# A change to a kernel

A Trainium2 kernel in Tile for eight cores. Each change is traced through the code before it is run; then its result is given, and at the end why.

## The inputs

From the reference program:

~~~python
kernel_name = 'mk_seq_preln_d1_jaxref_r2_464dff'
~~~

The reference program's inputs, by name, type and shape, before any split over the cores:

~~~text
L0_attn_x: bfloat16 [8, 1024, 512]
L0_attn_Wd_q_w: bfloat16 [512, 256]
L0_attn_Wd_q_b: bfloat16 [256]
L0_attn_Wu_q_w: bfloat16 [256, 512]
L0_attn_Wu_q_b: bfloat16 [512]
L0_attn_Wq_r_w: bfloat16 [256, 512]
L0_attn_Wq_r_b: bfloat16 [512]
L0_attn_Wk_r_w: bfloat16 [512, 512]
L0_attn_Wk_r_b: bfloat16 [512]
L0_attn_Wd_kv_w: bfloat16 [512, 256]
L0_attn_Wd_kv_b: bfloat16 [256]
L0_attn_Wu_k_w: bfloat16 [256, 512]
L0_attn_Wu_k_b: bfloat16 [512]
L0_attn_Wu_v_w: bfloat16 [256, 512]
L0_attn_Wu_v_b: bfloat16 [512]
L0_attn_Wo_w: bfloat16 [512, 512]
L0_attn_Wo_b: bfloat16 [512]
L0_ffn_W_r: bfloat16 [512, 512]
L0_ffn_W_k: bfloat16 [512, 512]
L0_ffn_W_v: bfloat16 [512, 512]
L0_ffn_mu_r: bfloat16 [512]
L0_ffn_mu_k: bfloat16 [512]
~~~

## The kernel

This version passes the check below. Parts that the changes do not touch are left out, as marked.

~~~python
import numpy as np
from concourse import mybir
BF = mybir.dt.bfloat16
F16 = mybir.dt.float16
F32 = mybir.dt.float32
I32 = mybir.dt.int32
AF = mybir.ActivationFunctionType
OP = mybir.AluOpType
AX = mybir.AxisListType
S, D, H, DH = 1024, 512, 16, 32
NT = S // 128
SCALE = float(1.0 / np.sqrt(528.0))
EPS = 1e-5
ALPHA = 3.6
SQRT_MAGIC = 0x1FBD1DF5
CHUNKS = [(0, 256), (256, 256), (512, 256), (768, 128), (896, 128)]
GROUPS = [1, 2, 3, 0]
FL = 16
RC_MAX, RC_MIN = 1e30, 1e-33
def input_shard_spec():
    return {"L0_attn_x": (("core_a", "core_b", "hbm"), None, None)}
def _tables():
    pos = np.arange(S, dtype=np.float32)[:, None]
# ... lines 24 to 34 left out
    fold = np.zeros((128, 2, 128), np.float32)
# ... lines 36 to 43 left out
    return tab, fold, ind, np.eye(128, dtype=np.float32)
def kernel(tc, ins, outs):
    nc = tc.nc
    out = outs[0]
    I = lambda n: ins["L0_attn_" + n]
    npdt = lambda d: mybir.dt.np(d)
    tab, fold, ind, eye = _tables()
# ... lines 51 to 55 left out
    with (
        tc.sbuf_pool(name="const", bufs=1) as cp,
        tc.sbuf_pool(name="act", bufs=1) as ap,
        tc.sbuf_pool(name="work", bufs=2) as wp,
        tc.sbuf_pool(name="pexp", bufs=7) as pexp,
        tc.psum_pool(name="pss", bufs=2) as pss,
        tc.psum_pool(name="psa", bufs=2) as psa,
        tc.psum_pool(name="psx", bufs=2) as psx,
    ):
        x_sb = ap.tile([128, NT, D], BF, name="x_sb")
        xv = I("x")[0].rearrange("(t p) d -> p t d", p=128)
        def xload(t, n):
            nc.sync.dma_start(out=x_sb[:, t:t + n, :], in_=xv[:, t:t + n, :])
        def cload(shape, dt, src, name, eng=None):
            t = cp.tile(shape, dt, name=name)
            (eng or nc.sync).dma_start(out=t[:], in_=src)
            return t
        def wload(name, kt, n, eng=None):
            return cload([128, kt, n], BF, I(name).rearrange("(k p) n -> p k n", p=128), "w_" + name, eng)
        def bload(ap_, n, name, eng=None):
            return cload([128, n], BF, ap_.rearrange("(k p) -> p k", p=128), "b_" + name, eng)
        def tload(src, kt, name, eng):
            w = cp.tile([128, kt, 512], BF, name=name)
            for k in range(kt):
                eng.dma_start_transpose(w[:, k, :], src[:, k * 128:(k + 1) * 128])
            return w
        xload(0, 2)
        wdkvT = tload(I("Wd_kv_w"), 2, "wdkvT", nc.scalar)
        eyeh = cload([128, 128], F16, eyeh_d[:, :], "eyeh")
        wukv = cp.tile([128, 4, 512], BF, name="wukv")
# ... lines 86 to 89 left out
        wkr = cp.tile([128, 4, 512], BF, name="wkr")
# ... lines 91 to 95 left out
        wuqr = cp.tile([128, 4, 512], BF, name="wuqr")
# ... lines 97 to 107 left out
        wo = wload("Wo_w", 4, 512)
# ... lines 109 to 115 left out
        onecol = cp.tile([128, 1], BF, name="onecol")
        nc.gpsimd.memset(onecol[:], 1.0)
        mhalf = cp.tile([128, 8], F32, name="mhalf")
        nc.gpsimd.memset(mhalf[:], -0.5)
        tiny = cp.tile([128, 8], F32, name="tiny")
        nc.gpsimd.memset(tiny[:], 0.0)
        nc.scalar.activation(tiny[:], tiny[:], AF.Exp)
        q_aug = ap.tile([128, 8, S], F16, name="q_aug")
        k_aug = ap.tile([128, 8, S], F16, name="k_aug")
        neg2 = float(np.array([-1.0, -1.0], np.float16).view(np.float32)[0])
        def aug_init(g, eng):
            for a in range(2):
                r0 = 64 * a + 32
                eng.memset(q_aug[r0:r0 + 32, 2 * g:2 * g + 2, :].bitcast(F32), 0.0)
                eng.memset(k_aug[r0:r0 + 32, 2 * g:2 * g + 2, :].bitcast(F32), neg2)
        onerow = cp.tile([1, 512], F16, name="onerow")
        v_aug = ap.tile([128, NT, H, 33], F16, name="v_aug")
        xnT = ap.tile([128, 4, S], F16, name="xnT", tag="ev0")
        xb = x_sb[:].bitcast(F16)
        xn2T = ap.tile([128, 4, 16 + S], F16, name="xn2T")
        rcall = ap.tile([128, 128], F32, name="rcall")
        wqS = cp.tile([128, 2, 512], F16, name="wqS")
        ctall = ap.tile([128, 4, S], F16, name="ctall", tag="ev1")
        ctq, ckv = ctall[:, 0:2, :], ctall[:, 2:4, :]
        wkE = cp.tile([128, 4, 512], F16, name="wkE")
        scn = [0]
        def scratch(shape=(128, 512), dt=F32):
            scn[0] += 1
            pool, tag = ((pss, "sc"), (psx, "px"), (psx, "px"), (pss, "sc"), (psx, "px"), (psa, "av"))[scn[0] % 5]
            return pool.tile(list(shape), dt, name="scr", tag=tag)
        lazy = [False]
        def steps(f):
            def call(*a, **k):
                it = f(*a, **k)
                if lazy[0]:
                    return it
                while True:
                    try:
                        next(it)
                    except StopIteration as e:
                        return e.value
            return call
        C512 = 0.262
        GA = GROUPS[0]
        @steps
        def fold(g, pre=False):
            p = (scratch() if pre else misc()).rearrange("p (c n) -> p c n", c=4)
            cs = slice(g * 128, g * 128 + 128)
            for c in range(4):
                for j in range(2):
                    nc.tensor.matmul(p[:, c, :], wdkvT[:, j, c * 128:(c + 1) * 128], wuk[:, j, cs], start=(j == 0), stop=False)
                nc.tensor.matmul(p[:, c, :], eyeb[:], wkr[:, c, cs], start=False, stop=True)
                yield 0.2
            if pre:
                nc.scalar.copy(wkE[:, :, cs], p[:])
            else:
                nc.vector.tensor_copy(wkE[:, :, cs], p[:])
        mv = ap.tile([128, NT, 2], F32, name="mv")
        ve1 = ap.tile([128, NT], F32, name="ve1")
        rs1 = ap.tile([128, NT], F32, name="rs1")
        def ln_stats(t, n):
            for u in range(t, t + n):
                st = wp.tile([128, 6], F32, name="st")
                nc.vector.bn_stats(st[:], x_sb[:, u, :])
                nc.vector.bn_aggr(mv[:, u, :], st[:])
            nc.vector.tensor_scalar_add(ve1[:, t:t + n], mv[:, t:t + n, 1], EPS)
            nc.gpsimd.tensor_tensor(rs1[:, t:t + n], ve1[:, t:t + n], mhalf[:, 0:n], op=OP.pow)
        xns = {}
        def ln_x(t):
            xn = wp.tile([128, D], F16, name="xn", bufs=4)
            nc.vector.tensor_scalar(xn[:], x_sb[:, t, :], mv[:, t, 0:1], rs1[:, t:t + 1], op0=OP.subtract, op1=OP.mult)
            xns[t] = xn
        def ln_t(t):
            xn = xns[t]
            pt = scratch((128, 4, 128), F16)
            for c in range(4):
                nc.tensor.transpose(pt[:, c, :], xn[:, c * 128:(c + 1) * 128], eyeh[:])
            nc.scalar.copy(xnT[:, :, t * 128:(t + 1) * 128], pt[:])
        bqv = cp.tile([128, 4], F32, name="bqv")
        bdt = cp.tile([128, 4], F32, name="bdt")
        bdf = {"q": bdt[:, 0:2], "kv": bdt[:, 2:4]}
        def bias_prep():
            for cs in (slice(GA * 128, GA * 128 + 128), slice(0, GA * 128), slice(GA * 128 + 128, 512)):
                if cs.stop > cs.start:
                    nc.gpsimd.tensor_tensor(wqS[:, :, cs], wuq[:, :, cs], wqr[:, :, cs], op=OP.add)
        kst_t, qst_t, ind_t, mean_t, rope_t = {}, {}, {}, {}, {}
        tailst = {"on": False, "n": 0}
        def misc(dt=F32):
            if tailst["on"]:
                tailst["n"] += 1
                if tailst["n"] % 2:
                    return pss.tile([128, 512], dt, name="pxs", tag="sc")
            return psx.tile([128, 512], dt, name="px", tag="px")
        def evac(o, p):
            if tailst["on"]:
                nc.scalar.copy(o, p)
            else:
                nc.vector.tensor_copy(o, p)
        @steps
        def ct_unit(kind, m, half, new=misc, pre=False):
            w, dst, b = (wdq, ctq, b_dq) if kind == "q" else (wdkv, ckv, b_dkv)
            cols = slice(half * 512, (half + 1) * 512)
            p = new()
            for c in range(4):
                nc.tensor.matmul(p[:], w[:, c, m * 128:(m + 1) * 128], xnT[:, c, cols], start=(c == 0), stop=(c == 3))
                yield C512
            if pre and m == 0:
                nc.scalar.activation(dst[:, m, cols], p[:], AF.Identity, bias=bdf[kind][:, m:m + 1])
            else:
                nc.vector.tensor_scalar_add(dst[:, m, cols], p[:], bdf[kind][:, m:m + 1])
        def slots(dst, g, half):
            cols = slice(half * 512, (half + 1) * 512)
            return [dst[64 * (j % 2):64 * (j % 2) + 32, 2 * g + j // 2, cols] for j in range(4)]
        @steps
        def k_unit(g, half, new=misc, pre=False):
            p = new()
            cols = slice(half * 512, (half + 1) * 512)
            extra = rope_t.get(half) if g == 0 else None
            for c in range(4):
                nc.tensor.matmul(p[:], wkE[:, c, g * 128:(g + 1) * 128], xnT[:, c, cols], start=(c == 0), stop=(c == 3 and extra is None))
                yield C512
            if extra is not None:
                nc.tensor.matmul(p[:], foldt[:, 1, :], extra[:], start=False, stop=True)
                yield C512
            if half == 0:
                st = wp.tile([128, 6], F32, name="kst")
                nc.vector.bn_stats(st[:], p[:])
                kmv = wp.tile([128, 3], F32, name="kmv", bufs=4)
                nc.vector.bn_aggr(kmv[:, 0:2], st[:])
                iv = wp.tile([128, 128], BF, name="iv", bufs=4)
                nc.vector.tensor_scalar(iv[:], indt[:], kmv[:, 1:2], None, op0=OP.mult)
                ind_t[g], mean_t[g] = iv, kmv
                nc.vector.tensor_scalar(kmv[:, 2:3], kmv[:, 0:1], -1.0, None, op0=OP.mult)
            kmv = mean_t[g]
            ks = wp.tile([128, 512], F16, name="ks")
            if pre:
                nc.scalar.activation(ks[:], p[:], AF.Identity, bias=kmv[:, 2:3])
            else:
                nc.vector.tensor_scalar(ks[:], p[:], kmv[:, 0:1], None, op0=OP.subtract)
            def put():
                for j, d in enumerate(slots(k_aug, g, half)):
                    if pre:
                        nc.vector.tensor_copy(d, ks[32 * j:32 * j + 32, :])
                    else:
                        nc.sync.dma_start(out=d, in_=ks[32 * j:32 * j + 32, :])
            if pre == "late":
                return put
            put()
        @steps
        def q_unit(g, half, new=misc, pre=False):
            p = new()
            cols = slice(half * 512, (half + 1) * 512)
            extra = rope_t.get(half) if g == 0 else None
            for c in range(2):
                nc.tensor.matmul(p[:], wqS[:, c, g * 128:(g + 1) * 128], ctq[:, c, cols], start=(c == 0), stop=(c == 1 and extra is None))
                yield C512
            if extra is not None:
                nc.tensor.matmul(p[:], foldt[:, 0, :], extra[:], start=False, stop=True)
                yield C512
            sq = wp.tile([128, 512], BF, name="sq", bufs=2)
            qst_t[(g, half)] = sq
            qs = wp.tile([128, 512], F16, name="qs")
            if pre:
                nc.scalar.activation(qs[:], p[:], AF.Identity, bias=bqv[:, g:g + 1])
            else:
                nc.vector.tensor_scalar_add(qs[:], p[:], bqv[:, g:g + 1])
            nc.vector.tensor_tensor(sq[:], qs[:], qs[:], op=OP.mult)
            for j, d in enumerate(slots(q_aug, g, half)):
                if pre:
                    nc.vector.tensor_copy(d, qs[32 * j:32 * j + 32, :])
                else:
                    nc.sync.dma_start(out=d, in_=qs[32 * j:32 * j + 32, :])
        @steps
        def m_unit(g, half, new=misc, pre=False, c0=0, c1=512):
            p = new()
            cs = slice(c0, c1)
            nc.tensor.matmul(p[:, cs], ind_t[g][:], qst_t[(g, half)][:, cs], start=True, stop=True)
            yield C512
            y = wp.tile([128, 512], I32, name="my", bufs=1)
            nc.vector.tensor_scalar(y[:, cs], p[:, cs].bitcast(I32), 1, None, op0=OP.logical_shift_right)
            nc.vector.tensor_scalar(y[:, cs], y[:, cs], float(SQRT_MAGIC), None, op0=OP.add)
            mr = wp.tile([128, 512], F16, name="mr", bufs=2)
            nc.vector.tensor_scalar(mr[:, cs], y[:, cs].bitcast(F32), 60000.0, None, op0=OP.min)
            cols = slice(half * 512 + c0, half * 512 + c1)
            for j in range(4):
                a, b = j % 2, 32 * (j ^ 1)
                d = q_aug[64 * a + 32:64 * a + 33, 2 * g + j // 2, cols]
                if not pre:
                    nc.sync.dma_start(out=d, in_=mr[b:b + 1, cs])
                elif j < 2 and c0 == 0:
                    nc.scalar.copy(d, mr[b:b + 1, cs])
                else:
                    nc.vector.tensor_copy(d, mr[b:b + 1, cs])
        @steps
        def v_unit(g, half, new=misc):
            p = new()
            for i in range(4):
                t = 4 * half + i
                for c in range(2):
                    nc.tensor.matmul(p[:, i * 128:(i + 1) * 128], ckv[:, c, t * 128:(t + 1) * 128], wuv[:, c, g * 128:(g + 1) * 128],
                                     start=(c == 0), stop=(c == 1))
                yield 0.13
            nc.vector.tensor_copy(v_aug[:, 4 * half:4 * half + 4, 4 * g:4 * g + 4, 0:32], p.rearrange("p (i h d) -> p i h d", i=4, d=32))
        wrs, wT = {}, {}
        def rope_setup():
            wk0 = cp.tile([128, 4, 64], F16, name="wk0")
            wq0 = cp.tile([128, 2, 64], F16, name="wq0")
            br = cp.tile([1, 128], F16, name="br_all")
            def spread(dst, src, o):
                nc.gpsimd.tensor_copy(dst[:, :, o:o + 32], src)
                sv = src.rearrange("p k (i e) -> p k i e", e=2)
                dv = dst[:, :, o + 32:o + 64].rearrange("p k (i e) -> p k i e", e=2)
                nc.gpsimd.tensor_copy(dv[:, :, :, 0:1], sv[:, :, :, 1:2])
                nc.gpsimd.tensor_copy(dv[:, :, :, 1:2], sv[:, :, :, 0:1])
# ... lines 330 to 336 left out
        def rope_unit(half):
            cols = slice(half * 512, (half + 1) * 512)
            p = misc()
            nc.tensor.matmul(p[:], wrs["b"][:], onerow[:], start=True, stop=False, skip_group_check=True)
            for c in range(2):
                nc.tensor.matmul(p[0:64, :], wrs["q0"][:, c, :], ctq[:, c, cols], start=False, stop=(c == 1), skip_group_check=True)
                yield C512
            for c in range(4):
                nc.tensor.matmul(p[64:128, :], wrs["k0"][:, c, :], xnT[:, c, cols], start=False, stop=(c == 3), skip_group_check=True)
                yield C512
            d = wp.tile([128, 512], F16, name="rd", bufs=2)
            nc.vector.tensor_tensor(d[:], p[:], tabt[:, cols], op=OP.mult)
            rope_t[half] = d
        def bias_unit2():
            bvb = wp.tile([128, 4, 128], F16, name="bvb", bufs=1)
            nc.vector.tensor_copy(bvb[:], b_uv[:].rearrange("p (m o) -> p m o", o=1).broadcast_to([128, 4, 128]))
            bo16 = wp.tile([1, 512], F16, name="bo16", bufs=1)
            nc.vector.tensor_copy(bo16[:], b_o[:])
            return bvb, bo16
        @steps
        def bias_unit3(bvb, bo16):
            p = misc()
            for m in range(4):
                nc.tensor.matmul(p[:], bvb[:, m, :], wo[:, m, :], start=(m == 0), stop=False)
                yield C512
            nc.tensor.matmul(p[:], onerow[:, 0:128], bo16[:], start=False, stop=True)
            bb = wp.tile([128, 512], F32, name="bb", bufs=1)
            nc.vector.tensor_copy(bb[:], p[:])
            for t in range(NT):
                nc.gpsimd.tensor_tensor(xb[:, t, :], x_sb[:, t, :], bb[:], op=OP.add)
        pts, avp, o_t = {}, {}, {}
        def qk(key):
            ci, g, ti = key
            q0, qn = CHUNKS[ci]
            kpt = 512 // qn
            kb, pj = kpt * (ti // 2), ti % 2
            sc = pss.tile([128, 2, 512], F32, name="sc", tag="sc")
            for ki in range(kpt):
                kt = kb + ki
                for a in range(2):
                    r = slice(64 * a, 64 * a + 64)
                    nc.tensor.matmul(sc[:, a, ki * qn:(ki + 1) * qn], k_aug[r, 2 * g + pj, kt * 128:(kt + 1) * 128],
                                     q_aug[r, 2 * g + pj, q0:q0 + qn], start=True, stop=True)
            pe = pexp.tile([128, 2, 512], BF, name="pe")
            nc.scalar.activation(pe[:], sc[:], AF.Exp, scale=SCALE)
            pts[key] = pe
        def av(key):
# ... lines 384 to 387 left out
            if ti == 0:
                avp[(ci, g)] = psa.tile([128, nt, 4, 33], F32, name="av", tag="av")
# ... lines 390 to 399 left out
            if ti == 2 * (NT // kpt) - 1:
                if ci not in o_t:
                    o_t[ci] = wp.tile([128, nt, D], F16, name="o_t", bufs=3)
# ... lines 403 to 409 left out
        def range_flag():
            hi = wp.tile([128, 1], F32, name="hi", bufs=1)
            nc.vector.reduce_max(hi[:], rcall[:], axis=AX.X)
            lo = wp.tile([128, 1], F32, name="lo", bufs=1)
            nc.vector.tensor_reduce(lo[:], rcall[:], axis=AX.X, op=OP.min)
            ok = wp.tile([128, 1], F32, name="ok", bufs=1)
            nc.vector.tensor_scalar(ok[:], hi[:], RC_MAX, None, op0=OP.is_le)
            ok2 = wp.tile([128, 1], F32, name="ok2", bufs=1)
            nc.vector.tensor_scalar(ok2[:], lo[:], RC_MIN, None, op0=OP.is_ge)
            both = wp.tile([128, 1], F32, name="both", bufs=1)
            nc.vector.tensor_tensor(both[:], ok[:], ok2[:], op=OP.mult)
            fl = wp.tile([128, FL], BF, name="fl", bufs=1)
            nc.vector.tensor_scalar(fl[:], both[:].broadcast_to([128, FL]), -1.0, 1.0, op0=OP.mult, op1=OP.add)
            held["flag"] = fl
        def read_flag():
            ev = held["every"]
            f = wp.tile([128, 1], F32, name="fred", bufs=1)
            nc.vector.reduce_max(f[:], ev[:, :, held["at"]], axis=AX.X)
            fb = wp.tile([128, 1], BF, name="fredb", bufs=1)
            nc.vector.tensor_copy(fb[:], f[:])
            p = misc()
            nc.tensor.matmul(p[0:1, 0:1], fb[:], onecol[:], start=True, stop=True)
            fi = wp.tile([1, 1], I32, name="fi", bufs=1)
            nc.vector.tensor_copy(fi[:], p[0:1, 0:1])
            return nc.values_load(fi[0:1, 0:1], min_val=0, max_val=128)
        def true_max():
            mx = wp.tile([128, NT, H], F32, name="mx", bufs=1)
            for h in range(H):
# ... lines 438 to 440 left out
                for t in range(NT):
                    sc = pss.tile([128, 2, 512], F32, name="scm", tag="sc")
                    for half in range(2):
                        nc.tensor.matmul(sc[:, half, :], q_aug[r, sl, t * 128:(t + 1) * 128], k_aug[r, sl, half * 512:(half + 1) * 512],
                                         start=True, stop=True)
                    nc.vector.reduce_max(mx[:, t, h:h + 1], sc[:].rearrange("p a b -> p (a b)"), axis=AX.X)
            mh = wp.tile([128, NT, H], F16, name="mh", bufs=1)
            nc.vector.tensor_scalar(mh[:], mx[:], 60000.0, -60000.0, op0=OP.min, op1=OP.max)
            mt = wp.tile([16, S], F16, name="mt", bufs=1)
            for t in range(NT):
                pt = misc(F16)
                nc.tensor.transpose(pt[0:16, 0:128], mh[:, t, :], eyeh[:])
                nc.vector.tensor_copy(mt[:, t * 128:(t + 1) * 128], pt[0:16, 0:128])
            for h in range(H):
                g, j = h // 4, h % 4
                r0 = 64 * (j % 2) + 32
                nc.sync.dma_start(out=q_aug[r0:r0 + 1, 2 * g + j // 2, :], in_=mt[h:h + 1, :])
        def safe_path():
            held["safe"] = True
            o_t.clear()
            true_max()
            for ci in range(len(CHUNKS)):
                for g in GROUPS:
                    for k in [k for k in keys if k[:2] == (ci, g)]:
                        qk(k)
                        av(k)
                for u in post(ci):
                    u[1]()
        def post(ci, tail=False):
# ... lines 470 to 475 left out
            def warm(n):
                if tailst["on"] and not held.get("safe"):
                    wm = pss.tile([128, 2, 512], F32, name="wm", tag="sc")
                    for i in range(n):
                        nc.tensor.matmul(wm[:, i % 2, :], eyeh[:], wo[:, 0, :], start=True, stop=True)
            @steps
            def oT_unit(u):
                pt = misc(F16).rearrange("p (c q) -> p c q", c=4)
                for c in range(4):
                    nc.tensor.transpose(pt[:, c, :], ot[:, u, c * 128:(c + 1) * 128], eyeh[:])
                yield 0.066
                o = wp.tile([128, 4, 128], F16, name="oT", bufs=3)
                evac(o[:], pt)
                stt[("oT", u)] = o
            @steps
            def wo_unit(u):
                p = misc()
                o = stt[("oT", u)]
                for c in range(4):
                    nc.tensor.matmul(p[:], o[:, c, :], wo[:, c, :], start=(c == 0), stop=(c == 3))
                yield C512
                x1 = wp.tile([128, D], F32, name="x1", bufs=4)
                nc.vector.tensor_tensor(x1[:], p[:], xb[:, t0 + u, :], op=OP.add)
                stt[("x1", u)] = x1
                st = wp.tile([128, 6], F32, name="st")
                nc.vector.bn_stats(st[:], x1[:])
                mv2 = wp.tile([128, 2], F32, name="mv2")
                nc.vector.bn_aggr(mv2[:], st[:])
                ve = wp.tile([128, 1], F32, name="ve2")
                nc.vector.tensor_scalar_add(ve[:], mv2[:, 1:2], EPS)
                rs = wp.tile([128, 1], F32, name="rs2")
                nc.gpsimd.tensor_tensor(rs[:], ve[:], mhalf[:, 0:1], op=OP.pow)
                stt[("ln", u)] = (mv2, rs)
            def xn_unit(u):
                warm(8)
                mv2, rs = stt[("ln", u)]
                x1 = stt[("x1", u)]
                xn = wp.tile([128, D], F16, name="xn", bufs=4)
                nc.vector.tensor_scalar(xn[:], x1[:], mv2[:, 0:1], rs[:], op0=OP.subtract, op1=OP.mult)
                stt[("xn", u)] = xn
            @steps
            def xT_unit(u):
                pt = misc(F16).rearrange("p (c q) -> p c q", c=4)
                xn = stt[("xn", u)]
                for c in range(4):
                    nc.tensor.transpose(pt[:, c, :], xn[:, c * 128:(c + 1) * 128], eyeh[:])
                    yield 0.066
                evac(xn2T[:, :, 16 + (t0 + u) * 128:16 + (t0 + u + 1) * 128], pt)
                warm(6)
                if u == nt - 1:
                    mix()
            def mix():
                xc = xn2T[:, :, 16 + q0:16 + q0 + qn]
                xp = xn2T[:, :, 15 + q0:15 + q0 + qn]
                dd = wp.tile([128, 4, qn], F16, name="dd", tag="dd", bufs=1)
                nc.vector.tensor_tensor(dd[:], xc, xp, op=OP.subtract)
                xk = wp.tile([128, 4, qn], F16, name="xk", tag="xk", bufs=1)
                for c in range(4):
                    nc.vector.scalar_tensor_tensor(xk[:, c, :], dd[:, c, :], mu_k[:, c:c + 1], xn2T[:, c, 15 + q0:15 + q0 + qn], op0=OP.mult, op1=OP.add)
                xr = wp.tile([128, 4, qn], F16, name="xr", tag="xr", bufs=1)
                for c in range(4):
                    nc.vector.scalar_tensor_tensor(xr[:, c, :], dd[:, c, :], mu_r[:, c:c + 1], xn2T[:, c, 15 + q0:15 + q0 + qn], op0=OP.mult, op1=OP.add)
                stt["xk"], stt["xr"] = xk, xr
                stt["ka"] = wp.tile([128, 4, qn], BF, name="ka", tag="ka", bufs=1)
            mper = 512 // qn
            @steps
            def k_u(i):
                p = misc()
                for mi in range(mper):
                    m = i * mper + mi
                    for c in range(4):
                        nc.tensor.matmul(p[:, mi * qn:(mi + 1) * qn], wT["W_k"][:, c, m * 128:(m + 1) * 128], stt["xk"][:, c, :],
                                         start=(c == 0), stop=(c == 3))
                        yield C512 * qn / 512
                kr = wp.tile([128, 512], BF, name="kr")
                if tailst["on"]:
                    nc.scalar.activation(kr[:], p[:], AF.Relu)
                else:
                    nc.vector.tensor_scalar_max(kr[:], p[:], 0.0)
                eng = nc.vector if ci >= len(CHUNKS) - 2 else nc.gpsimd
                eng.tensor_tensor(stt["ka"][:, i * mper:(i + 1) * mper, :].rearrange("p m q -> p (m q)"), kr[:], kr[:], op=OP.mult)
            @steps
            def r_u(u):
                if flagged(u):
                    range_flag()
                p = misc()
                for c in range(4):
                    nc.tensor.matmul(p[:], stt["xr"][:, c, u * 128:(u + 1) * 128], wT["W_r"][:, c, :], start=(c == 0), stop=(c == 3))
                    yield C512
                th = wp.tile([128, 512], BF, name="th", bufs=3)
                nc.scalar.activation(th[:], p[:], AF.Tanh, scale=0.5)
                stt[("th", u)] = th
            @steps
            def v_u(u):
                p = misc()
                for c in range(4):
                    nc.tensor.matmul(p[:], stt["ka"][:, c, u * 128:(u + 1) * 128], wT["W_v"][:, c, :], start=(c == 0), stop=(c == 3))
                    yield C512
                w_ = wp.tile([128, 512], F32, name="w_", bufs=1)
                fl = flagged(u)
                cuts = ((0, 256), (256, 256)) if fl else ((0, 512),)
                parts = []
                for i, (c0, cn) in enumerate(cuts):
                    cs = slice(c0, c0 + cn)
                    nc.vector.scalar_tensor_tensor(w_[:, cs], stt[("th", u)][:, cs], 1.0, p[:, cs], op0=OP.add, op1=OP.mult)
                    n = cn + (FL if fl and i == 0 else 0)
                    mine = wp.tile([128, D], BF, name="mine", bufs=3)
                    if n > cn:
                        nc.vector.tensor_copy(mine[:, cn:n], held["flag"][:])
                    nc.vector.scalar_tensor_tensor(mine[:, 0:cn], w_[:, cs], 0.5, stt[("x1", u)][:, cs], op0=OP.mult, op1=OP.add)
                    parts.append((mine, c0, cn, n))
                send(u, parts)
            def flagged(u):
                return not held.get("safe") and ci == len(CHUNKS) - 1 and u == nt - 1
            def send(u, parts):
                dsts = []
                for mine, c0, cn, n in parts:
                    every = ap.tile([128, 8, n], BF, name="every", tag="ev%d" % ((sent[0] + 2) % 3) if c0 == 0 else "evl")
# ... lines 594 to 602 left out
                        cc.wait_inc(sem, inc, acquire=[e[:]])
                for e, (mine, c0, cn, n) in zip(dsts, parts):
                    nc.sync.dma_start(out=out.rearrange("r (t p) d -> p r t d", p=128)[:, :, t0 + u, c0:c0 + cn], in_=e[:, :, 0:cn])
            for u in range(nt):
                units.append((2 if u == 0 else 0, lambda u=u: oT_unit(u)))
            for u in range(nt):
                units.append((1 if u == 0 else 0, lambda u=u: wo_unit(u)))
            for u in range(nt):
                units.append((2 if u == 0 else 0, lambda u=u: xn_unit(u), 0))
            for u in range(nt):
                units.append((1 if u == 0 else 0, lambda u=u: xT_unit(u)))
            for i in range(4 // mper):
                units.append((2 if i == 0 else 0, lambda i=i: k_u(i)))
            for u in range(nt):
                units.append((0, lambda u=u: r_u(u)))
            for u in range(nt):
                units.append((1000 if ci == len(CHUNKS) - 2 else 1 if u == 0 else 0, lambda u=u: v_u(u)))
            return units
        def first_group():
            g = GROUPS[0]
            aug_init(g, nc.gpsimd)
            nc.gpsimd.memset(v_aug[:, :, :, 32:33], 1.0)
            ln_stats(0, 2)
            ln_stats(2, 2)
            fold(g, True)
            ln_x(0)
            ln_x(1)
            ln_t(0)
            ln_t(1)
            ln_x(2)
            ln_x(3)
            ln_stats(4, 2)
            ln_t(2)
            ln_t(3)
            fold(GROUPS[1], True)
            ln_stats(6, 2)
            for t in range(4, 8):
                ln_x(t)
            nc.vector.tensor_copy(bdf["q"], b_dq[:])
            nc.vector.tensor_add(bqv[:], b_uq[:], b_qr[:])
            bias_prep()
            put_k = k_unit(g, 0, scratch, "late")
            ct_unit("q", 0, 0, scratch, True)
            ct_unit("q", 1, 0, scratch, True)
            ln_t(4)
            ln_t(5)
            put_k()
            nc.vector.tensor_copy(bdf["kv"], b_dkv[:])
            q_unit(g, 0, scratch, True)
            ln_t(6)
            ln_t(7)
            m_unit(g, 0, scratch, True, 0, 256)
            ct_unit("kv", 0, 0, scratch, True)
            ct_unit("kv", 1, 0, scratch, True)
            nc.gpsimd.memset(onerow[:], 1.0)
            nc.gpsimd.memset(xn2T[:, :, 0:16], 0.0)
            for gg in GROUPS[1:]:
                aug_init(gg, nc.gpsimd)
            rope_setup()
        def ffn_load():
            for nm in ("W_k", "W_r", "W_v"):
                w = cp.tile([128, 4, 512], BF, name="wT_" + nm)
                for k in range(4):
                    nc.sync.dma_start_transpose(w[:, k, :], ins["L0_ffn_" + nm][:, k * 128:(k + 1) * 128])
                wT[nm] = w
        VERB = True
        GAP, QK_T, AV_T, EXP_T = 0.95, 0.65, 0.32, 1.85
        EARLY, RATE, CAP = 1.5, 0.95, 1.5
        order = []
        for g in GROUPS:
            order += [(0, g), (1, g)]
        for ci in range(2, len(CHUNKS)):
            order += [(ci, g) for g in GROUPS]
        keys = []
        for ci, g in order:
            kpt = 512 // CHUNKS[ci][1]
            keys += [(ci, g, ti) for ti in range(2 * (NT // kpt))]
        queues, sent = [], [0]
        clock, now = [0.0], {"it": None, "q": None}
        def chain(units):
            queues.append({"u": list(units), "ready": clock[0], "n": len(queues)})
        held = {}
        need = {}
        high, low = [], []
        def mark(key, q):
            need[key] = (q, len(q))
        high += [(0, lambda: v_unit(GA, 0))]
        mark(("av", 0, GA, 0), high)
        high += [(0, lambda: k_unit(GA, 1, misc, True))]
        mark((0, GA, 4), high)
        high += [(0, lambda: m_unit(GA, 0, misc, True, 256, 512))]
        mark((1, GA, 0), high)
        high += [(0, lambda m=m: ct_unit("kv", m, 1)) for m in range(2)]
        high += [(0, lambda: v_unit(GA, 1))]
        mark(("av", 0, GA, 4), high)
        for g in GROUPS[1:]:
            if g == 0:
                high += [(0, lambda m=m: ct_unit("q", m, 1)) for m in range(2)]
                high += [(0, lambda: rope_unit(0)), (0, lambda: rope_unit(1))]
            if g in GROUPS[2:]:
                high += [(0, lambda g=g: fold(g))]
            high += [(0, lambda g=g: q_unit(g, 0)), (0, lambda g=g: k_unit(g, 0)),
                     (0, lambda g=g: k_unit(g, 1)), (0, lambda g=g: m_unit(g, 0))]
            mark((0, g, 0), high)
            high += [(0, lambda g=g: v_unit(g, 0)), (0, lambda g=g: v_unit(g, 1))]
            mark(("av", 0, g, 0), high)
            if g == GROUPS[1]:
                high += [(0, lambda: bias_unit3(*bias_unit2()))]
        ffn_load()
        for i, g in enumerate(GROUPS):
            low += [(0, lambda g=g: q_unit(g, 1))]
            if i > 0:
                low += [(1, lambda g=GROUPS[i - 1]: m_unit(g, 1))]
                mark((2, GROUPS[i - 1], 0), low)
        low += [(1, lambda: m_unit(GROUPS[-1], 1))]
        mark((2, GROUPS[-1], 0), low)
        total = {id(high): len(high), id(low): len(low)}
        def step():
            try:
                c = next(now["it"])
            except StopIteration:
                now["q"]["ready"] = clock[0]
                now["it"] = None
                return 0.0
            clock[0] += c
            return c
        def begin(qd):
            u = qd["u"].pop(0)
            lazy[0] = len(u) == 2
            it = u[1]()
            lazy[0] = False
            if it is None:
                qd["ready"] = clock[0]
            else:
                now["it"], now["q"] = it, qd
        def finish_unit():
            while now["it"] is not None:
                step()
        def force(key):
            if key in need:
                q, n = need[key]
                qd = queues[0 if q is high else 1]
                if total[id(q)] - len(qd["u"]) < n or now["q"] is qd:
                    finish_unit()
                while total[id(q)] - len(qd["u"]) < n:
                    begin(qd)
                    finish_unit()
        chain(high)
        chain(low)
        def fill(credit):
            while credit > 0:
                if now["it"] is not None:
                    credit -= step()
                    continue
                for qd in queues:
                    if qd["u"] and clock[0] >= qd["ready"] + GAP * qd["u"][0][0]:
                        begin(qd)
                        break
                else:
                    break
            return credit
        E = mybir.EngineType
        with tc.manual_schedule(engines={E.PE, E.Activation, E.DVE, E.Pool}):
            first_group()
            done = set()
            def av_batch(ks):
                for k in ks:
                    force(("av",) + k)
                    fin = av(k)
                    if fin:
                        done.add(fin)
                        ci = fin[0]
                        if all((ci, g) in done for g in GROUPS):
                            chain(post(ci))
            prev, pos, credit = [], 0, 0.0
            while pos < len(keys):
                cur = keys[pos:pos + 2]
                begun = clock[0]
                credit = min(credit + (EARLY if pos < 16 or pos >= len(keys) - 16 else RATE), CAP)
                pos += 2
                for k in cur:
                    force(k)
                    qk(k)
                clock[0] += QK_T
                credit = fill(credit / 2) + credit / 2
                av_batch(prev)
                clock[0] += AV_T
                credit = fill(credit)
                clock[0] = max(clock[0], begun + EXP_T)
                prev = cur
                if VERB: print("P", pos, round(clock[0], 1), round(clock[0] - begun, 2), [len(q["u"]) for q in queues])
            finish_unit()
            av_batch(prev)
            for qd in queues[:-1]:
# ... lines 797 to 809 left out
~~~

## The check

Each version is built for the chip and then run in the instruction-level simulator with its race detector on. The run must end, and the outputs must be finite and agree with the reference within bounds. A version can fail by a data race, a semaphore race, a deadlock, NaN or inf, wrong values, a read of memory that it has not written, or a refusal by the build. The simulator fills memory that was never written with NaN and refuses most reads of bytes that still belong to an earlier tile. Tile gives a tile its slot at its first write; tiles of one tag take their slots in the order in which the code first writes them, while other ready work may be reordered; a deadlock over slots is found when the kernel is built.

## Change 1, to the kernel above

~~~diff
--- before.py
+++ after.py
@@ -523,8 +523,8 @@
                 evac(xn2T[:, :, 16 + (t0 + u) * 128:16 + (t0 + u + 1) * 128], pt)
                 warm(6)
                 if u == nt - 1:
-                    mix()
-            def mix():
+                    mix_k()
+            def mix_k():
                 xc = xn2T[:, :, 16 + q0:16 + q0 + qn]
                 xp = xn2T[:, :, 15 + q0:15 + q0 + qn]
                 dd = wp.tile([128, 4, qn], F16, name="dd", tag="dd", bufs=1)
@@ -532,11 +532,14 @@
                 xk = wp.tile([128, 4, qn], F16, name="xk", tag="xk", bufs=1)
                 for c in range(4):
                     nc.vector.scalar_tensor_tensor(xk[:, c, :], dd[:, c, :], mu_k[:, c:c + 1], xn2T[:, c, 15 + q0:15 + q0 + qn], op0=OP.mult, op1=OP.add)
+                stt["dd"], stt["xk"] = dd, xk
+                stt["ka"] = wp.tile([128, 4, qn], BF, name="ka", tag="ka", bufs=1)
+            def mix_r():
+                dd = stt["dd"]
                 xr = wp.tile([128, 4, qn], F16, name="xr", tag="xr", bufs=1)
                 for c in range(4):
                     nc.vector.scalar_tensor_tensor(xr[:, c, :], dd[:, c, :], mu_r[:, c:c + 1], xn2T[:, c, 15 + q0:15 + q0 + qn], op0=OP.mult, op1=OP.add)
-                stt["xk"], stt["xr"] = xk, xr
-                stt["ka"] = wp.tile([128, 4, qn], BF, name="ka", tag="ka", bufs=1)
+                stt["xr"] = xr
             mper = 512 // qn
             @steps
             def k_u(i):
@@ -603,20 +606,23 @@
                         cc.wait_inc(sem, inc, acquire=[e[:]])
                 for e, (mine, c0, cn, n) in zip(dsts, parts):
                     nc.sync.dma_start(out=out.rearrange("r (t p) d -> p r t d", p=128)[:, :, t0 + u, c0:c0 + cn], in_=e[:, :, 0:cn])
+            w = qn / 256
             for u in range(nt):
-                units.append((2 if u == 0 else 0, lambda u=u: oT_unit(u)))
+                units.append((1.0 if u == 0 else None, lambda u=u: oT_unit(u), 0.4))
             for u in range(nt):
-                units.append((1 if u == 0 else 0, lambda u=u: wo_unit(u)))
+                units.append((0.0 if u == 0 else None, lambda u=u: wo_unit(u), 1.4))
             for u in range(nt):
-                units.append((2 if u == 0 else 0, lambda u=u: xn_unit(u), 0))
+                units.append((0.8, lambda u=u: xn_unit(u), 0.5, 0))
             for u in range(nt):
-                units.append((1 if u == 0 else 0, lambda u=u: xT_unit(u)))
+                units.append((0.0 if u == 0 else None, lambda u=u: xT_unit(u), 0.4 if u < nt - 1 else 0.4 + 2.2 * w))
             for i in range(4 // mper):
-                units.append((2 if i == 0 else 0, lambda i=i: k_u(i)))
+                units.append((0.0 if i == 0 else None, lambda i=i: k_u(i), 0.4))
+                if i == 0:
+                    units.append((None, mix_r, 1.6 * w, 0))
             for u in range(nt):
-                units.append((0, lambda u=u: r_u(u)))
+                units.append((0.0 if u == 0 else None, lambda u=u: r_u(u), 0.0))
             for u in range(nt):
-                units.append((1000 if ci == len(CHUNKS) - 2 else 1 if u == 0 else 0, lambda u=u: v_u(u)))
+                units.append((1000 if ci == len(CHUNKS) - 2 else 1.0 if u == 0 else None, lambda u=u: v_u(u), 1.3))
             return units
         def first_group():
             g = GROUPS[0]
@@ -666,8 +672,8 @@
                     nc.sync.dma_start_transpose(w[:, k, :], ins["L0_ffn_" + nm][:, k * 128:(k + 1) * 128])
                 wT[nm] = w
         VERB = True
-        GAP, QK_T, AV_T, EXP_T = 0.95, 0.65, 0.32, 1.85
-        EARLY, RATE, CAP = 1.5, 0.95, 1.5
+        QK_T, AV_T, EXP_T = 0.75, 0.42, 1.9
+        RATE1, RATE2, CAP = 0.8, 1.0, 1.5
         order = []
         for g in GROUPS:
             order += [(0, g), (1, g)]
@@ -678,7 +684,7 @@
             kpt = 512 // CHUNKS[ci][1]
             keys += [(ci, g, ti) for ti in range(2 * (NT // kpt))]
         queues, sent = [], [0]
-        clock, now = [0.0], {"it": None, "q": None}
+        clock, dve, px, now = [0.0], [0.0], [0.0, 0.0], {"it": None, "q": None}
         def chain(units):
             queues.append({"u": list(units), "ready": clock[0], "n": len(queues)})
         held = {}
@@ -686,55 +692,58 @@
         high, low = [], []
         def mark(key, q):
             need[key] = (q, len(q))
-        high += [(0, lambda: v_unit(GA, 0))]
+        high += [(None, lambda: v_unit(GA, 0), 0.65)]
         mark(("av", 0, GA, 0), high)
-        high += [(0, lambda: k_unit(GA, 1, misc, True))]
+        high += [(None, lambda: k_unit(GA, 1, misc, True), 0.9)]
         mark((0, GA, 4), high)
-        high += [(0, lambda: m_unit(GA, 0, misc, True, 256, 512))]
+        high += [(None, lambda: m_unit(GA, 0, misc, True, 256, 512), 1.0)]
         mark((1, GA, 0), high)
-        high += [(0, lambda m=m: ct_unit("kv", m, 1)) for m in range(2)]
-        high += [(0, lambda: v_unit(GA, 1))]
+        high += [(None, lambda m=m: ct_unit("kv", m, 1), 0.6) for m in range(2)]
+        high += [(None, lambda: v_unit(GA, 1), 0.65)]
         mark(("av", 0, GA, 4), high)
         for g in GROUPS[1:]:
             if g == 0:
-                high += [(0, lambda m=m: ct_unit("q", m, 1)) for m in range(2)]
-                high += [(0, lambda: rope_unit(0)), (0, lambda: rope_unit(1))]
+                high += [(None, lambda m=m: ct_unit("q", m, 1), 0.6) for m in range(2)]
+                high += [(None, lambda: rope_unit(0), 0.7), (None, lambda: rope_unit(1), 0.7)]
             if g in GROUPS[2:]:
-                high += [(0, lambda g=g: fold(g))]
-            high += [(0, lambda g=g: q_unit(g, 0)), (0, lambda g=g: k_unit(g, 0)),
-                     (0, lambda g=g: k_unit(g, 1)), (0, lambda g=g: m_unit(g, 0))]
+                high += [(None, lambda g=g: fold(g), 0.6)]
+            high += [(None, lambda g=g: q_unit(g, 0), 1.0), (None, lambda g=g: k_unit(g, 0), 0.9),
+                     (None, lambda g=g: k_unit(g, 1), 0.9), (None, lambda g=g: m_unit(g, 0), 1.0)]
             mark((0, g, 0), high)
-            high += [(0, lambda g=g: v_unit(g, 0)), (0, lambda g=g: v_unit(g, 1))]
+            high += [(None, lambda g=g: v_unit(g, 0), 0.65), (None, lambda g=g: v_unit(g, 1), 0.65)]
             mark(("av", 0, g, 0), high)
             if g == GROUPS[1]:
-                high += [(0, lambda: bias_unit3(*bias_unit2()))]
+                high += [(None, lambda: bias_unit3(*bias_unit2()), 2.0)]
         ffn_load()
         for i, g in enumerate(GROUPS):
-            low += [(0, lambda g=g: q_unit(g, 1))]
+            low += [(None, lambda g=g: q_unit(g, 1), 1.0)]
             if i > 0:
-                low += [(1, lambda g=GROUPS[i - 1]: m_unit(g, 1))]
+                low += [(0.0, lambda g=GROUPS[i - 1]: m_unit(g, 1), 1.0)]
                 mark((2, GROUPS[i - 1], 0), low)
-        low += [(1, lambda: m_unit(GROUPS[-1], 1))]
+        low += [(0.0, lambda: m_unit(GROUPS[-1], 1), 1.0)]
         mark((2, GROUPS[-1], 0), low)
         total = {id(high): len(high), id(low): len(low)}
         def step():
             try:
                 c = next(now["it"])
             except StopIteration:
-                now["q"]["ready"] = clock[0]
+                dve[0] = max(dve[0], clock[0] + 0.15) + now["u"][2]
+                now["q"]["ready"] = dve[0] + 0.1
+                px.append(dve[0])
                 now["it"] = None
                 return 0.0
             clock[0] += c
             return c
         def begin(qd):
             u = qd["u"].pop(0)
-            lazy[0] = len(u) == 2
+            lazy[0] = len(u) == 3
             it = u[1]()
             lazy[0] = False
             if it is None:
-                qd["ready"] = clock[0]
+                dve[0] = max(dve[0], clock[0]) + u[2]
+                qd["ready"] = dve[0] + 0.1
             else:
-                now["it"], now["q"] = it, qd
+                now.update(it=it, q=qd, u=u)
         def finish_unit():
             while now["it"] is not None:
                 step()
@@ -749,18 +758,30 @@
                     finish_unit()
         chain(high)
         chain(low)
+        def can(qd):
+            if not qd["u"]:
+                return False
+            u = qd["u"][0]
+            return (u[0] is None or clock[0] >= qd["ready"] + u[0]) and (len(u) == 4 or clock[0] >= px[-2])
         def fill(credit):
             while credit > 0:
                 if now["it"] is not None:
                     credit -= step()
                     continue
                 for qd in queues:
-                    if qd["u"] and clock[0] >= qd["ready"] + GAP * qd["u"][0][0]:
+                    if can(qd):
                         begin(qd)
                         break
                 else:
                     break
             return credit
+        def whole(n):
+            for i in range(n):
+                for qd in queues:
+                    if qd["u"]:
+                        begin(qd)
+                        finish_unit()
+                        break
         E = mybir.EngineType
         with tc.manual_schedule(engines={E.PE, E.Activation, E.DVE, E.Pool}):
             first_group()
@@ -778,16 +799,30 @@
             while pos < len(keys):
                 cur = keys[pos:pos + 2]
                 begun = clock[0]
-                credit = min(credit + (EARLY if pos < 16 or pos >= len(keys) - 16 else RATE), CAP)
+                early = pos < 8
+                credit = min(credit + (RATE1 if pos < 58 else RATE2), CAP)
                 pos += 2
                 for k in cur:
                     force(k)
                     qk(k)
                 clock[0] += QK_T
-                credit = fill(credit / 2) + credit / 2
+                had = clock[0]
+                if early:
+                    whole(1)
+                else:
+                    credit = fill(credit / 2) + credit / 2
                 av_batch(prev)
+                if early:
+                    whole(1)
+                    credit = 0.0
+                else:
+                    credit = fill(credit)
+                if clock[0] - had < 0.2 and not early:
+                    wm = psx.tile([128, 512], F32, name="wm", tag="px") if px[-2] <= clock[0] and now["it"] is None else None
+                    if wm is not None:
+                        nc.tensor.matmul(wm[:, 0:384], eyeh[:], wo[:, 0, 0:384], start=True, stop=True)
+                        px.append(clock[0])
                 clock[0] += AV_T
-                credit = fill(credit)
                 clock[0] = max(clock[0], begun + EXP_T)
                 prev = cur
                 if VERB: print("P", pos, round(clock[0], 1), round(clock[0] - begun, 2), [len(q["u"]) for q in queues])
~~~

### Trace

1. The diff, hunk by hunk.
 - `mix` becomes `mix_k` (writes `dd`, `xk`, allocates `ka`) plus `mix_r` (reads `dd`, writes `xr`); tags dd, xk, xr, ka keep `bufs=1`.
 - Post units become three-tuples (gate, call, DVE cost); `xn_unit` and `mix_r` have four entries. `mix_r` sits after `k_u(0)`.
 - Constants become `QK_T, AV_T, EXP_T`, `RATE1, RATE2, CAP`; `dve` and `px` are host-side lists.
 - `high` and `low` get tuples in the same order. `step` and `begin` account DVE time and test `len(u) == 3`.
 - `can` and `whole` are new. The main loop has an early phase and a filler matmul into a `wm` tile of psx tag px.

2. Tuple handling. `lazy[0] = len(u) == 3` makes every decorated unit return its generator. The four-entry units are `xn_unit`, printed without `@steps`, and `mix_r`, a plain function; both run at once and return None. `begin` then reads `u[2]`, 0.5 or 1.6·w, both present. `step` reads `now["u"][2]`, and `now.update(it=it, q=qd, u=u)` precedes every step. `px` starts with two entries, so `px[-2]` exists. Every printed `high` and `low` entry has three fields. Nothing is undefined here.

3. Does any reader of `xr` or `dd` lack its writer? For qn=256, mper=2, the list is oT×2, wo×2, xn×2, xT×2, k_u(0), mix_r, k_u(1), r_u×2, v_u×2. The last `xT_unit` calls `mix_k`, which sets `stt["dd"]`, `stt["xk"]` and `stt["ka"]`. `mix_r` sets `stt["xr"]` before the first `r_u`. For qn=128, mper=4, there is one `k_u`, then `mix_r`, then one `r_u`. `safe_path` runs `u[1]()` in list order, so it gets the same sequence. `mix_r` re-reads xn2T columns from 15+q0 to 15+q0+qn, which this chunk and earlier data already wrote; a later chunk writes columns further right. This place holds.

4. Early phase. `early = pos < 8` covers pos 0, 2, 4 and 6, with two `whole(1)` each: eight units, all from `high`. They are v(1,0), k(1,1), m(1,0 upper), ct kv 0, ct kv 1, v(1,1), q(2,0), k(2,0). `first_group` emitted all eight xnT blocks, ctq half 0, ckv half 0, wkE for groups 1 and 2, and the aug memsets. Can `whole` overwrite a live generator? In these trips `fill` is not called and `force` ends with `finish_unit`, so `now["it"]` is None. The buffers of sq (2): q(1,0) is read by m(1,0 upper), the third unit, before q(2,0), the seventh, takes the other slot.

5. Can `low` run before its inputs exist? q(1,1) needs ctq half 1, which `high` makes under g == 0. In `fill` the `high` head has gate None, and its px test equals that of a `low` head, so `low` starts only once `high` is empty. Within `low` the order q1 q2 m1 q3 m2 q0 m3 m0 keeps at most two sq tiles live, so two buffers suffice.

6. The `wm` filler. It is taken only when `now["it"]` is None, so no half-filled px tile is open. It writes columns 0 to 383 of one 2 KiB bank with `start=True, stop=True`, operands eyeh and wo, the pair `warm` already uses. No instruction reads it, so its slot frees when the matmul ends. The bank count stays at pss 4, psa 2, psx 2, total 8. The two preceding px readers are already in the DVE or ACT order ahead of it, so the slot wait can be met.

7. Slot order across post queues is the sensitive place. Under `manual_schedule` DVE follows emission order. `dd` now lives from `mix_k` to `mix_r`. Question: can `mix_k` of chunk 1 precede `mix_r` of chunk 0? That would make DVE wait on its own later instruction. Keys (0,0) are 48 to 55 and (1,0) are 56 to 63, so post(0) is chained at pos 56 and post(1) at pos 64, four trips or about 7.6 later. Post(0) comes first in `queues`. After its last xT at T, `ready` is at least T+2.85 (0.15+0.4+2.2+0.1). In that gap the `px[-2]` test lets about one psx unit of post(1) through. Post(1) would already need to stand at its last xT, but it has its own gates of 1.0, then two wo costs, then 0.8 twice. It trails by several trips. Once `k_u(0)` ends, `mix_r` has gate None and needs no px, so it is picked next. The order dd0 written, dd0 read, dd1 written follows.

8. `mv2` and `rs2` have the default two buffers and live from `wo_unit` to `xn_unit`. A third `mv2`, from post(1)'s first wo, must follow post(0)'s first xn. `low` drains by roughly pos 60. Post(0) then runs oT near 58 to 60, wo near 60 to 62, and xn about two trips later, near 64 to 66, the second near 66 to 68. Post(1) cannot start oT until 1.0 after pos 64, and its wo waits for the modelled DVE end, so near pos 68. Post(0)'s xn units are tried first whenever ready. The margin is about one trip; it points to the right order but is not exact, since forced `high` work shifts the modelled clock.

9. Other single buffers. `xr1` needs chunk 0's `r_u` matmuls, which run on PE and are evacuated by ACT; a DVE write waiting there does not block them. `ka1`, written by Pool in `k_u`, may wait for chunk 0's `v_u`, but those matmuls need px and older `ka`, neither behind that Pool write; two `kr` buffers absorb both chunk 1 units. `x1` has four buffers for two chunks of two. `o` has three and is consumed by wo before the next chunk's oT. Chunks 2 and 3 are chained 16 and 8 trips later, with post(2) past its xn units by then. Chunk 3's `v_u` is gated at 1000 and is left to the closing loop `for qd in queues[:-1]`, whose body is left out.

10. Values. The arithmetic of both mixes is unchanged, and only emission order moves. Semaphores between engines come from tile tracking, so new neighbours on DVE or PE bring no unordered access.

11. Weighing. No operand, shape or name is wrong in the printed lines. The riskiest new access is `mix_r` reading `dd` across `k_u(0)`; queue priority with gate None closes it. The remaining doubt is the `mv2` slot order when two post queues overlap, which would be a slot deadlock at build. The traced timing keeps post(0)'s xn ahead, so a pass is the forecast.

Verdict before the run: it passes the check (chance of passing: 66 in 100).

### Result

The version deadlocked.

~~~text
concourse.bass_interp.DeadlockException: Deadlock detected!
Tile mv2_2064 (needed by I-2065, InstBNStatsAggregate from kernel.py::503) is waiting for a slot of tag 'mv2' (without tag= or offset=, a tile's tag is its name) of pool 'work' (bufs=2); all of that tag's slots are held by mv2_1958, mv2_2049.
If the tiles on a line above must be live at the same time, raise bufs= for their tag or give some of them another tag.
Core 0, ins I-2067, InstTensorScalarPtr from kernel.py::505 deadlocked waiting for instruction I-2065, InstBNStatsAggregate from kernel.py::503 to complete in instruction I-2067
Core 0, ins I-2069, InstTensorTensor from kernel.py::507 deadlocked waiting for instruction I-2067, InstTensorScalarPtr from kernel.py::505 to complete in instruction I-2069
Core 0, ins I-2087, InstReciprocal from kernel.py::405 deadlocked waiting for instruction I-2067, InstTensorScalarPtr from kernel.py::505 to start in instruction I-2087
Core 0, ins I-2088, InstTensorTensor from kernel.py::406 deadlocked waiting for instruction I-2087, InstReciprocal from kernel.py::405 to complete in instruction I-2088
Core 0, ins I-2104, InstTensorScalarPtr from kernel.py::514 deadlocked waiting for instruction I-2088, InstTensorTensor from kernel.py::406 to start in instruction I-2104
Core 0, ins I-2175, InstTensorCopy from kernel.py::213 deadlocked waiting for instruction I-2104, InstTensorScalarPtr from kernel.py::514 to start in instruction I-2175
Core 0, ins I-2177, InstMatmult from kernel.py::521 deadlocked waiting for instruction I-2104, InstTensorScalarPtr from kernel.py::514 to complete in instruction I-2177
Core 0, ins I-2178, InstMatmult from kernel.py::521 deadlocked waiting for instruction I-2104, InstTensorScalarPtr from kernel.py::514 to complete in instruction I-2178
Core 0, ins I-2178, InstMatmult from kernel.py::521 deadlocked waiting for instruction I-2177, InstMatmult from kernel.py::521 to start in instruction I-2178
Core 0, ins I-2179, InstMatmult from kernels/ti
~~~

## Trying a fix

Step 8 found it. mv2_2049 and mv2_2064 are adjacent `wo_unit` calls of one queue; mv2_1958 still awaits the other queue's `xn_unit`, held by the new 0.8 gate. Three tiles meet two buffers. `rs2` shares that lifetime; two chunks of two need four each.

~~~diff
--- before.py
+++ after.py
@@ -500,9 +500,9 @@
                 st = wp.tile([128, 6], F32, name="st")
                 nc.vector.bn_stats(st[:], x1[:])
-                mv2 = wp.tile([128, 2], F32, name="mv2")
+                mv2 = wp.tile([128, 2], F32, name="mv2", bufs=4)
                 nc.vector.bn_aggr(mv2[:], st[:])
                 ve = wp.tile([128, 1], F32, name="ve2")
                 nc.vector.tensor_scalar_add(ve[:], mv2[:, 1:2], EPS)
-                rs = wp.tile([128, 1], F32, name="rs2")
+                rs = wp.tile([128, 1], F32, name="rs2", bufs=4)
                 nc.gpsimd.tensor_tensor(rs[:], ve[:], mhalf[:, 0:1], op=OP.pow)
                 stt[("ln", u)] = (mv2, rs)
~~~

Four buffers cover every `mv2` and `rs2` of two overlapping chunks, as `x1` and `xn` already do, so the third statistics write no longer waits for a later `xn_unit`. The extra space is small, a few padded slots. The remaining risk is a hidden order fault on `dd`, `xk` or `th`, whose buffers stay fewer; the shared modelled DVE clock and queue priority keep chunk 0 ahead there. Chance of passing: 80 in 100.

The patched version passed the check.

The run confirms that more `mv2` and `rs2` slots remove the deadlock. It tested neither of the two lines alone, and the patched version was not run on a chip. The message names only `mv2`, so the try's "two chunks of two need four each" is not shown for `rs2`: its third tile is written by Pool, and a Pool write that waits there does not by itself hold back the `xn_unit` on DVE. The patch cures the fault for the check, keeps the whole change and costs a few small slots. "mv2_1958 still awaits the other queue's `xn_unit`" is an inference, since the message does not name the reader of that tile. It fits the lines, which put a line 514 instruction, the one in `xn_unit`, behind the waiting write on DVE: I-2104 waits for I-2088, that for I-2087, that for I-2067 and that for I-2065. `dd`, `xk`, `xr` and `ka` still have one buffer, guarded by the order of emission alone.

## Why change 1 failed

A tile's slot frees only after its last reader, and `tc.manual_schedule` fixes DVE to emission order. A DVE write that waits for a reader emitted later on DVE can therefore never start.

Before the change the second `xn_unit` had gate 0 against the plain clock, so it was ready as soon as the first had run, and `fill`, which looks at the queues from the first one again, took it before any unit of post(1). That the first `xn_unit` came before post(1)'s first `wo_unit` was timing; no line enforced it.

On a chip. The build stops while the instructions are being ordered, so no program exists and nothing reaches a chip.

The trace in hindsight. Step 8 named the right tag and failure but closed it on estimates. Its "Post(0)'s xn units are tried first whenever ready" says nothing of the time when they are not ready, and then `fill` goes on to post(1). The trip numbers came from no run of `dve`, `px` and `credit`, and a margin of one trip was called enough.

Step 8 also asked only that post(1)'s first wo follow post(0)'s first xn. With two slots, post(1)'s second wo must likewise follow post(0)'s second xn, which the 0.8 gate delays. Counting the `mv2` tiles that two chunks of two can hold, against two buffers and no code that forbids the overlap, would have shown the risk.

Step 7 orders `dd` by the same kind of estimate. The patched version still has one `dd` and passes, so its order came out right in this schedule; nothing enforces it. Step 9's "a DVE write waiting there does not block them" does not follow either: each `r_u` takes a tile from `misc()`, and if that psx slot is still held by a tile whose DVE evacuation stands behind the waiting write, the matmuls wait too. The pass shows only that this did not happen here.

To carry over. When a change to an emission scheduler gates a consumer unit so that another queue may be served first, count the tiles of each tag that can be live across both queues against `bufs`, and do not let an estimated clock stand for an enforced order on an in-order engine.
